# A change to a kernel

A Trainium2 kernel in raw Bass. Each change is traced through the code before it is run; then its result is given, and at the end why.

## The inputs

The reference program's inputs, by name, type and shape:

~~~text
x: float32 [2, 1024, 256]
cond_1024: float32 [2, 256]
L0_cond_Wx: float32 [256, 256]
L0_cond_Wh: float32 [256, 256]
L0_cond_b: float32 [256]
L0_ffn_shared_w1: float32 [1024, 256]
L0_ffn_shared_w2: float32 [256, 1024]
L0_ffn_experts_w1: float32 [8, 1024, 256]
L0_ffn_experts_w2: float32 [8, 256, 1024]
L0_ffn_gate_w: float32 [8, 256]
~~~

## The kernel

This version passes the check below. Parts that the changes do not touch are left out, as marked.

~~~python
from contextlib import ExitStack
import numpy as np
import concourse.bass as bass
from concourse import mybir
F32 = mybir.dt.float32
F16 = mybir.dt.float16
BF16 = mybir.dt.bfloat16
U32 = mybir.dt.uint32
ALU = mybir.AluOpType
ACT = mybir.ActivationFunctionType
AX = mybir.AxisListType
P = 128
B, T, D = 2, 1024, 256
HID = 1024
E = 8
SHARED = 0
TOP = 2
K = D // P
Q = HID // P
NTOK = B * T
C = P // B
L = T // C
COLS = C * B
EXACT_ROUNDS = 2
SPECULATIVE_ROUNDS = 1 + EXACT_ROUNDS
MAX_F16 = 65504.0
TOLERANCE = 2.0 ** -18
EXPECTED_SAME = P * K * (COLS - B)
TILES = NTOK // P
SLOT_TILES = (TOP * NTOK + E * (P - 1)) // P
COMMON_TILES = SLOT_TILES // 4 * 4 + 1
LOOPED = COMMON_TILES // 4 * 4 - 4
ALL_TILES = TILES + SLOT_TILES
META = 4
ROW = D + 16
BANK = 512
BLOCK = 2 * COLS
BLOCKS = NTOK // BLOCK
ARRIVALS = ((0, 1), (1, 2), (2, 4), (4, BLOCKS))
HALVES = HID // BANK
TPB = BANK // P
WCOLS = K * HID + Q * D
MATRIX = WCOLS // 2
CHUNK = BANK
CHUNKS = WCOLS // CHUNK
WIDE = 2 * CHUNK
WIDES = WCOLS // WIDE
FFNS = E + 1
EXPONENT = 14
STATE_SCALE = float(2 ** EXPONENT)
LEAST_MAX = 2.0 ** -40
EXPONENT_MASK = 0x7F800000
SCALE_BITS = float((EXPONENT + 2 * 127) << 23)
UP_UNSCALE = 2.0 ** (-2 * EXPONENT)
HIDDEN_SCALE = 1.0 / D
DOWN_UNSCALE = D * 2.0 ** (-2 * EXPONENT)
RING = 4
SPACE = 2 * K * NTOK + 2 * HID - 512
AHEAD = 2
SORT_FROM = 2
SORT_TILES = TILES // 2
EARLY_WIDES = 6 * WIDES - 1
BOUND_BATCHES = ((0, 2), (2, 3), (3, 4), (4, 5), (5, 6), (6, FFNS))
FOUND_BY_DVE = BOUND_BATCHES[0][1]
WIDE_FINDS_FROM = FOUND_BY_DVE + L // CHUNKS
SPLIT_FROM = 6
LATE_WIDES = BOUND_BATCHES[-1][0] * WIDES
LATE_SPLITS = tuple(range(LATE_WIDES + (3 * n + 1) // 2, LATE_WIDES + (3 * n + 4) // 2) for n in range(TILES - 2 - SPLIT_FROM))
def found_upto(f):
    return (min(f, WIDE_FINDS_FROM) - FOUND_BY_DVE) * CHUNKS + max(f - WIDE_FINDS_FROM, 0) * WIDES
LAST = FFNS - 1
def build(nc, x_cols, x_rows, h0_cols, wx, wh, bias, weights, gate_cols, out):
    ctx = ExitStack()
    with ctx:
        def sb(name, shape, dt=F32):
            return ctx.enter_context(nc.sbuf_tensor(name, shape, dt))
        def sem(name):
            return ctx.enter_context(nc.semaphore(name))
        sorted_rows = nc.dram_tensor("sorted_rows", [SLOT_TILES, P, ROW], F32).ap()
        sorted_slots = sorted_rows.rearrange("t p r -> (t p) r")
        w_slots = sb("w_slots", [P, FFNS * CHUNKS + 2, CHUNK])
        w_split = w_slots[:].rearrange("p s c -> p (s c)").bitcast(F16)
        chunk_bound = sb("chunk_bound", [P, FFNS, CHUNKS])
# ... lines 84 to 88 left out
        tile_scales = sb("tile_scales", [P, ALL_TILES, 3])
        states = sb("states", [P, K, L + 1, COLS])
        space = sb("space", [P, SPACE])
# ... lines 92 to 98 left out
        before = sb("before", [P, P])
# ... lines 100 to 107 left out
        same_count_u = sb("same_count_u", [P, 1], U32)
        x16 = sb("x16", [P, RING, 2, K, P], F16)
        guess = x16[:, 0]
        wh_guess = x16[:, 1].rearrange("p a k n -> p (a k n)").rearrange("p (k n) -> p k n", k=K)
        at = [0]
        def carve(*shape):
            n = int(np.prod(shape))
            v = space[:, at[0]:at[0] + n]
            at[0] += n
            assert at[0] <= SPACE
            if len(shape) == 1:
                return v
            if len(shape) == 2:
                return v.rearrange("p (a b) -> p a b", a=shape[0])
            return v.rearrange("p (a b c) -> p a b c", a=shape[0], b=shape[1])
        hr = carve(RING, ROW)
        hr16 = hr.rearrange("p u r -> p (u r)").bitcast(F16).rearrange("p (u r) -> p u r", u=RING)
        magnitudes = space[:, 0:CHUNK].bitcast(BF16)
        hidden = carve(HID)
        hidden_rows = [v.bitcast(F16).rearrange("p (s n) -> p s n", s=2) for v in (
            recurrence_w[:].rearrange("p a k n -> p (a k n)"), carve(HID))]
        hiddenT = carve(2 * Q * P).bitcast(F16).rearrange("p (b s q n) -> p b s q n", b=2, s=2, q=Q)
        ys = carve(RING, D)
        x_res = carve(2, D)
        slots_u = carve(TILES, TOP).bitcast(U32)
        meta = carve(TILES, META)
        sorted_meta = carve(SLOT_TILES, META)
        expert_of = carve(SLOT_TILES)
        chosen_here = carve(RING)
        expert_u = carve(SLOT_TILES).bitcast(U32)
# ... lines 138 to 143 left out
        drift_ok = hidden[:, n_drift:2 * n_drift].rearrange("p (k n) -> p k n", k=K)
        routing_at = at[0]
        logits = carve(TILES, E)
        best_from = at[0]
        best = carve(TILES, E)
        best_at = carve(TILES, E).bitcast(U32)
        chosen = carve(TOP, TILES)
        gap = carve(TILES)
        half_tanh = carve(TILES)
        onehot = carve(TOP, TILES, E)
        picked = carve(TILES, E)
        earlier = carve(E, TILES)
        per_tile = carve(E, TILES)
        running = carve(E, TILES)
        restart = carve(E, TILES)
        slot_of = carve(E, TILES)
        masked = space[:, best_from:best_from + TOP * TILES * E].rearrange("p (t e) -> p t e", e=E)
        filled = logits.rearrange("p t e -> p (t e)").rearrange("p (e t) -> p e t", e=E)
        tiles_of = carve(E)
        tiles_upto = carve(E)
        base = carve(E)
        slots = carve(TOP, TILES)
        ended = carve(SLOT_TILES, E)
        is_expert = ended
        differs = space[:, routing_at:routing_at + SLOT_TILES - 1]
        scale_parts = space[:, routing_at:routing_at + SLOT_TILES * E].rearrange("p (t e) -> p t e", e=E)
        Z = [[ctx.enter_context(nc.psum_tensor(f"z{p}{m}", [P, BANK], F32)) for m in range(K)] for p in range(2)]
        PY = [ctx.enter_context(nc.psum_tensor(f"py{u}", [P, BANK], F32)) for u in range(2)]
        ahead = [Z[0], Z[1], PY]
        PX, PX1 = (ctx.enter_context(nc.psum_tensor(f"px{u}", [P, BANK], F32)) for u in range(2))
        row_bank = [PX, PX1]
        wx_in, wh_in, x_in = sem("wx_in"), sem("wh_in"), [sem(f"x_in{n}") for n in range(len(ARRIVALS))]
        bias_in, h0_in, gate_in = sem("bias_in"), sem("h0_in"), sem("gate_in")
        w_in = [sem(f"w_in{f}") for f in range(FFNS)]
        bound_ok, found = sem("bound_ok"), sem("found")
        bound_all_ok, split_ok, high_ok = sem("bound_all_ok"), sem("split_ok"), sem("high_ok")
        x_res_in = [sem(f"x_res_in{u}") for u in range(2)]
        xs_in = [sem(f"xs_in{u}") for u in range(RING)]
        consts = sem("consts")
        identity_ok, pad_ok = sem("identity_ok"), sem("pad_ok")
        xproj_mm, xproj_ok = sem("xproj_mm"), sem("xproj_ok")
        start_ok = sem("start_ok")
        z_mm = [sem(f"z_mm{m}") for m in range(K)]
        h_ok = [sem(f"h_ok{k}") for k in range(K)]
        start_ok_general = sem("start_ok_general")
        z_mm_general = [sem(f"z_mm_general{m}") for m in range(K)]
        h_ok_general = [sem(f"h_ok_general{k}") for k in range(K)]
        drift_counted, drift_summed, drift_known = sem("drift_counted"), sem("drift_summed"), sem("drift_known")
        guess_ok = sem("guess_ok")
        x_hi_general, x_lo_general, up_mm_general, logits_general = (
            sem(n) for n in "x_hi_general x_lo_general up_mm_general logits_general".split())
        tiles_ok, tails_ok = sem("tiles_ok"), sem("tails_ok")
        logits_mm, gap_ok, tanh_ok, picked_ok, prefix_mm, prefix_read, routed = (
            sem(n) for n in "logits_mm gap_ok tanh_ok picked_ok prefix_mm prefix_read routed".split())
        chain = sem("chain")
        x_hi_ok, x_lo_ok, up_mm, hidden_ok, h_hi_ok, h_lo_ok, down_mm, y_ok = (
            sem(n) for n in "x_hi_ok x_lo_ok up_mm hidden_ok h_hi_ok h_lo_ok down_mm y_ok".split())
        turned = [[sem(f"turned_{part}{p}") for p in range(2)] for part in ("hi", "lo")]
        row_mm, row_hi, row_ok, row_copied = sem("row_mm"), sem("row_hi"), sem("row_ok"), sem("row_copied")
        sorted_ok = [sem(f"sorted_ok{u}") for u in range(RING)]
        meta_in, idx_ok, idx_step = sem("meta_in"), sem("idx_ok"), sem("idx_step")
        stored = [sem(f"stored{u}") for u in range(RING)]
        added = [sem(f"added{u}") for u in range(RING)]
        padded, padded_out = sem("padded"), sem("padded_out")
        pool_waited, sp_waited, act_waited = sem("pool_waited"), sem("sp_waited"), sem("act_waited")
        block = ctx.enter_context(nc.Block())
        GENERAL_ROUNDS = C - EXACT_ROUNDS
        def outs_of(t):
            return 16 * (t // RING) if t >= RING else None
        def column(k, j):
            return states[:, k, bass.ds(j, 1), :].rearrange("p a n -> p (a n)")
        def weight(f, at, n, part):
            c, start = divmod(at, WIDE)
            return w_split[:, bass.ds(f * (2 * WCOLS) + (2 * c + part) * WIDE + start, n)]
        highs_by_act = [late[0] for late in LATE_SPLITS]
        def wide(c):
            f, m = c // WIDES, c % WIDES // (WIDES // 2)
            high, low = (w_split[:, (2 * c + part) * WIDE:(2 * c + part + 1) * WIDE] for part in range(2))
            return w_slots[:, 2 * c + 2:2 * c + 4].rearrange("p s c -> p (s c)"), high, low, w_scale[:, f, m:m + 1]
        @block.sync
        def _(sp):
# ... lines 225 to 237 left out
            sp.dma_start(sorted_rows.rearrange("t p r -> p t r"),
                         pad_row[:].unsqueeze(1).broadcast_to([P, SLOT_TILES, ROW])).then_inc(padded, 16)
            sp.dma_start(out[NTOK:NTOK + P, :], pad_row[:, 0:D]).then_inc(padded_out, 16)
            x_tiles = x_rows.rearrange("(t p) d -> t p d", p=P)
            out_tiles = out.rearrange("(t p) d -> t p d", p=P)
            def tile_of(dram, t):
                return dram[bass.ds(t, 1), :, :].rearrange("a p d -> (a p) d")
            def store(g):
                u = g % RING
                sp.wait_ge(y_ok, g + 1)
                sp.dma_start(out_tiles[g], ys[:, u]).then_inc(stored[u], 16)
                if g + 2 < TILES:
                    sp.dma_start(x_res[:, u % 2], x_tiles[g + 2]).then_inc(x_res_in[u % 2], 16)
            def turn(g, p):
                for part, ready in ((0, h_hi_ok), (1, h_lo_ok)):
                    sp.wait_ge(ready, g * HALVES + HALVES)
                    sp.sem_inc(sp_waited, 1)
                    if part == 0 and not (isinstance(g, int) and g < AHEAD):
                        sp.wait_ge(down_mm, g - 1)
                        sp.sem_inc(sp_waited, 1)
                    sp.dma_start_transpose(hiddenT[:, p, part], hidden_rows[p][:, part]).then_inc(turned[part][p], 16)
            sorted_x = sorted_rows.rearrange("t p r -> (t p) r").bitcast(F16).rearrange("(t p) r -> t p r", p=P)
            def load(t, u):
                sp.wait_ge(up_mm, (t + (TILES - RING + 1)) * HALVES)
                sp.sem_inc(sp_waited, 1)
                sp.dma_start_transpose(x16[:, u].rearrange("p a k n -> p (a k) n"),
                                       sorted_x[bass.ds(t, 1), :, 0:2 * D].rearrange("a p d -> (a p) d")).then_inc(xs_in[u], 16)
            def load_meta(start, tiles):
                sp.dma_start(sorted_meta[:, bass.ds(start, tiles)],
                             sorted_rows[bass.ds(start, tiles), :, D:D + META].rearrange("t p r -> p t r")).then_inc(meta_in, 16)
            for g in range(TILES):
                turn(g, g % 2)
                if g == 0:
                    sp.wait_ge(up_mm, 3 * HALVES)
                    for n in range(2):
                        sp.dma_start(x_res[:, n], x_tiles[n]).then_inc(x_res_in[n], 16)
                if g > AHEAD:
                    store(g - AHEAD - 1)
                if g == TILES - 3:
                    for u in range(RING):
                        sp.wait_ge(sorted_ok[u], 16 * TOP * TILES // RING)
                    load(0, 0)
                    load(1, 1)
                    load_meta(0, 2 * RING)
                elif g > TILES - 3:
                    load(g - TILES + RING, g - TILES + RING)
            for t in range(RING):
# ... lines 285 to 288 left out
            with sp.Fori(1, LOOPED // RING) as i:
                for u in range(RING):
                    turn(i * RING + (TILES + u), u % 2)
                    load(i * RING + (RING + u), u)
                    if u == 0:
                        sp.wait_ge(idx_ok, i + 1)
                        sp.sem_inc(sp_waited, 1)
                        load_meta(i * RING + RING, RING)
            for t in range(LOOPED, COMMON_TILES):
# ... lines 298 to 310 left out
        def _(pool):
            nc.gpsimd.memset(identity[:], 0.0).then_inc(identity_ok, 1)
            nc.gpsimd.memset(before[:], 1.0).then_inc(identity_ok, 1)
            nc.gpsimd.memset(pad_row[:], 0.0).then_inc(pad_ok, 1)
            nc.gpsimd.memset(ones[:], 1.0).then_inc(consts, 1)
            pool.wait_ge(identity_ok, 2)
            nc.gpsimd.affine_select(out=identity[:], in_=identity[:], compare_op=ALU.not_equal, fill=1.0,
                                    base=0, pattern=[[-1, P]], channel_multiplier=1).then_inc(identity_ok, 1)
# ... lines 319 to 325 left out
            nc.gpsimd.iota(iota_outs[:], pattern=[[16, SLOT_TILES // RING + 1], [0, RING]], base=0,
                           channel_multiplier=0, allow_small_or_imprecise_dtypes=True).then_inc(consts, 1)
            pool.wait_ge(pad_ok, 1)
            nc.gpsimd.iota(pad_row[:, D:D + 1], pattern=[[1, 1]], base=NTOK, channel_multiplier=1,
                           allow_small_or_imprecise_dtypes=True).then_inc(pad_ok, 2)
            def waited(semaphore, value):
                pool.wait_ge(semaphore, value)
                pool.sem_inc(pool_waited, 1)
            def reduce_bounds(n):
                start, end = BOUND_BATCHES[n]
                if n == 0:
                    pool.wait_ge(bound_ok, 2)
                else:
                    pool.wait_ge(found, found_upto(end))
                nc.gpsimd.partition_all_reduce(chunk_bound_all[:, start:end].rearrange("p f c -> p (f c)"),
                                               chunk_bound[:, start:end].rearrange("p f c -> p (f c)"),
                                               P, bass.bass_isa.ReduceOp.max).then_inc(bound_all_ok, 1)
            for n in range(len(BOUND_BATCHES) - 1):
                reduce_bounds(n)
            reduce_bounds(len(BOUND_BATCHES) - 1)
            nc.gpsimd.memset(hr[:, :, D + META:ROW], 0.0).then_inc(tails_ok, 1)
            pool.wait_ge(routed, 1)
            def label(t):
                nc.gpsimd.tensor_copy(hr[:, t % RING, D:D + META], meta[:, t]).then_inc(row_copied, 1)
            for t in range(RING):
                label(t)
            pool.wait_ge(padded, 16)
            pool.wait_ge(tails_ok, 1)
            for t in range(TILES):
                pool.wait_ge(row_copied, t + 1)
                waited(row_ok, t + 1)
                for k in range(TOP):
                    nc.gpsimd.indirect_dma_start(
                        out=sorted_slots, out_offset=bass.IndirectOffsetOnAxis(slots_u[:, t, k:k + 1], 0),
                        in_=hr[:, t % RING], in_offset=None).then_inc(sorted_ok[t % RING], 16)
                if 1 <= t and t - 1 + RING < TILES:
                    waited(sorted_ok[(t - 1) % RING], 16 * TOP * ((t - 1) // RING + 1))
                    label(t - 1 + RING)
            pool.wait_ge(tiles_ok, 1)
            used = pool.value_load(used_u[0:1, 0:1], min_val=1, max_val=SLOT_TILES)
            def add(t):
                u = t % RING
                waited(idx_ok, t // RING + 1)
                if 1 <= t <= RING:
                    waited(added[(t - 1) % RING], outs_of(t + 3))
                elif t:
                    neighbour = pool.value_load(neighbour_out[0:1, t:t + 1], min_val=16, max_val=outs_of(SLOT_TILES + RING))
                    waited(added[(t - 1) % RING], neighbour)
                if t >= 2:
                    waited(added[(t - 2) % RING], outs_of(t + 2))
                waited(y_ok, t + (TILES + 1))
                nc.gpsimd.indirect_dma_start(
                    out=out, out_offset=bass.IndirectOffsetOnAxis(token_idx[:, t:t + 1], 0),
                    in_=ys[:, u], in_offset=None, compute_op=ALU.add).then_inc(added[u], 16)
            def all_added(end):
                for t in range(end - RING, end):
                    pool.wait_ge(added[t % RING], outs_of(t + RING))
            pool.wait_ge(padded_out, 16)
            for u in range(RING):
                pool.wait_ge(stored[u], 16 * TILES // RING)
            for t in range(COMMON_TILES):
                add(t)
# ... lines 388 to 393 left out
        def _(dve):
            links = [0]
            def link(instruction):
                links[0] += 1
                instruction.then_inc(chain, 1)
                dve.wait_ge(chain, links[0])
# ... lines 400 to 406 left out
            def next_start(h, count, started):
                for k in range(K):
                    dve.wait_ge(h[k], count)
                nc.vector.tensor_copy(states[:, :, 0, B:COLS], states[:, :, L, 0:COLS - B]).then_inc(started, 1)
            def find_largest(f):
                dve.wait_ge(w_in[f], 16)
                return nc.vector.tensor_reduce(chunk_bound[:, f], w_slots[:, f * CHUNKS + 2:(f + 1) * CHUNKS + 2],
                                               AX.X, ALU.max, apply_absolute_value=True)
# ... lines 415 to 429 left out
            def split(c, high_by_act=False):
                whole, high, low, scale = wide(c)
                if c:
                    dve.wait_ge(split_ok, c)
                if high_by_act:
                    dve.wait_ge(high_ok, highs_by_act.index(c) + 1)
                else:
                    link(nc.vector.tensor_scalar(high, whole, scale, None, ALU.mult))
                nc.vector.scalar_tensor_tensor(low, whole, scale, high, ALU.mult, ALU.subtract).then_inc(split_ok, 1)
            def split_upto(end):
                for c in range(split_done[0], end):
                    split(c)
                split_done[0] = end
# ... lines 443 to 450 left out
            for n in range(1, len(BOUND_BATCHES) - 1):
                find_scales(n)
                split_upto(min(BOUND_BATCHES[n][1] * WIDES, EARLY_WIDES))
            def states_low(g, ready=x_hi_ok, done=x_lo_ok):
                dve.wait_ge(ready, g + 1)
                nc.vector.scalar_tensor_tensor(x16[:, g % RING, 1], states[:, :, g + 1], STATE_SCALE, x16[:, g % RING, 0],
                                               ALU.mult, ALU.subtract).then_inc(done, 1)
            for g in range(2):
                states_low(g)
# ... lines 460 to 462 left out
            link(nc.vector.tensor_mul(drift_ok, drift, drift))
            link(nc.vector.tensor_scalar(drift, drift_ok, TOLERANCE ** 2, None, ALU.is_le))
            nc.vector.tensor_reduce(same_count[:], drift, AX.XY, ALU.add).then_inc(drift_counted, 1)
            dve.wait_ge(drift_summed, 1)
            nc.vector.tensor_copy(same_count_u[:], PY[0][:, 0:1]).then_inc(drift_known, 1)
            dve.wait_ge(drift_known, 1)
            same = dve.value_load(same_count_u[0:1, 0:1], min_val=0, max_val=EXPECTED_SAME)
# ... lines 470 to 474 left out
                    states_low(g, x_hi_general, x_lo_general)
                dve.wait_ge(logits_general, 1)
            dve.engine_nop()
            def hidden_low(g, p, n, h):
                dve.wait_ge(h_hi_ok, g * HALVES + (h + 1))
                if h == 0 and n is not None:
                    dve.wait_ge(turned[1][p], n)
                half = slice(h * BANK, (h + 1) * BANK)
                nc.vector.scalar_tensor_tensor(
                    hidden_rows[p][:, 1, half], hidden[:, half],
                    tile_scales[:, bass.ds(g, 1), 1:2].rearrange("p a n -> p (a n)"),
                    hidden_rows[p][:, 0, half], ALU.mult, ALU.subtract).then_inc(h_lo_ok, 1)
            def row_low(t):
                dve.wait_ge(row_hi, t + 1)
                nc.vector.scalar_tensor_tensor(hr16[:, t % RING, D:2 * D], row_bank[t % 2][:, 0:D], STATE_SCALE,
                                               hr16[:, t % RING, 0:D], ALU.mult, ALU.subtract).then_inc(row_ok, 1)
            def shared_y(g):
                u = g % RING
                dve.wait_ge(x_res_in[u % 2], 16 * (g // 2 + 1))
                if g >= RING:
                    dve.wait_ge(stored[u], 16 * (g // RING))
                dve.wait_ge(down_mm, g + 1)
                nc.vector.scalar_tensor_tensor(ys[:, u], PY[u % 2][:, 0:D], tile_scales[:, g, 2:3], x_res[:, u % 2],
                                               ALU.mult, ALU.add).then_inc(y_ok, 1)
            def index(n, arrived, tiles=RING):
                def column(source, j):
                    return source[:, bass.ds(n * RING, tiles), j:j + 1].rearrange("p t a -> p (t a)")
                def here(source):
                    return source[:, bass.ds(n * RING, tiles)]
                gate = chosen_here[:, 0:tiles]
                dve.wait_ge(meta_in, arrived)
                nc.vector.tensor_copy(here(token_idx), column(sorted_meta, 0))
                nc.vector.tensor_tensor(gate, column(sorted_meta, 3), here(expert_of), ALU.is_equal).then_inc(idx_step, 1)
                dve.wait_ge(idx_step, n * 3 + 1)
                nc.vector.tensor_mul(gate, gate, column(sorted_meta, 2)).then_inc(idx_step, 1)
                dve.wait_ge(idx_step, n * 3 + 2)
                nc.vector.tensor_add(gate, gate, column(sorted_meta, 1)).then_inc(idx_step, 1)
                dve.wait_ge(idx_step, n * 3 + 3)
                nc.vector.tensor_mul(here(y_scale), gate, tile_scales[:, bass.ds(n * RING + TILES, tiles), 2:3].rearrange(
                    "p t a -> p (t a)")).then_inc(idx_ok, 1)
            def route_gap():
                dve.wait_ge(logits_mm, 1)
                link(nc.vector.tensor_copy(logits, PX[:, 0:TILES * E].rearrange("p (t e) -> p t e", e=E)))
                for t in range(TILES):
                    last = nc.vector.max(best[:, t], logits[:, t])
                link(last)
                nc.vector.tensor_sub(gap, best[:, :, 1], best[:, :, 0]).then_inc(gap_ok, 1)
            def route_best():
                for t in range(TILES):
                    last = nc.vector.max_index(best_at[:, t], best[:, t], logits[:, t])
                link(last)
            def route_choice():
# ... lines 527 to 534 left out
                link(last)
                nc.vector.tensor_add(picked, onehot[:, 0], onehot[:, 1]).then_inc(picked_ok, 1)
                link(nc.vector.memset(restart, 1.0))
                link(nc.vector.memset(restart[:, :, 0:1], 0.0))
            def route_gates():
                dve.wait_ge(tanh_ok, 1)
                nc.vector.tensor_copy(meta[:, :, 0], token_no[:])
                nc.vector.tensor_scalar(meta[:, :, 1], half_tanh, 0.5, 0.5, ALU.mult, ALU.add)
                nc.vector.tensor_scalar_mul(meta[:, :, 2], half_tanh, -1.0)
                nc.vector.tensor_copy(meta[:, :, 3], chosen[:, 0])
            def route_slots():
# ... lines 546 to 550 left out
                flat = lambda v: v.rearrange("p e t -> p (e t)")
                link(nc.vector.tensor_tensor_scan(flat(running), flat(restart), flat(per_tile), 0.0, ALU.mult, ALU.add))
                link(nc.vector.tensor_tensor(filled, running[:, :, TILES - 1:TILES].broadcast_to([P, E, TILES]),
                                             iota_full[:].unsqueeze(1).broadcast_to([P, E, TILES]), ALU.is_gt))
                link(nc.vector.tensor_reduce(tiles_of, filled, AX.X, ALU.add))
                link(nc.vector.tensor_tensor_scan(tiles_upto, ones[:, 0:E], tiles_of, 0.0, ALU.mult, ALU.add))
                nc.vector.tensor_copy(used_u, tiles_upto[:, E - 1:E])
            def route_rows():
# ... lines 559 to 561 left out
                link(nc.vector.tensor_scalar_mul(tiles_upto, base, float(P)))
                link(nc.vector.tensor_sub(slot_of, running, per_tile))
                link(nc.vector.tensor_add(slot_of, slot_of, earlier))
                link(nc.vector.tensor_add(slot_of, slot_of, tiles_upto.unsqueeze(2).broadcast_to([P, E, TILES])))
                for k in range(TOP):
                    last = nc.vector.tensor_mul(masked[:, k * TILES:(k + 1) * TILES], onehot[:, k], slot_of.rearrange("p e t -> p t e"))
                link(last)
                link(nc.vector.tensor_reduce(slots.rearrange("p k t -> p (k t)"), masked, AX.X, ALU.add))
                for k in range(TOP):
                    last = nc.vector.tensor_copy(slots_u[:, :, k], slots[:, k])
                last.then_inc(routed, 1)
            def route_tiles():
                link(nc.vector.tensor_reduce(expert_of, ended, AX.X, ALU.add))
                link(nc.vector.tensor_tensor(differs, expert_of[:, 1:SLOT_TILES], expert_of[:, 0:SLOT_TILES - 1], ALU.not_equal))
                link(nc.vector.scalar_tensor_tensor(differs, expert_of[:, 1:SLOT_TILES], float(E), differs, ALU.is_ge, ALU.max))
                dve.wait_ge(consts, 7)
                nc.vector.scalar_tensor_tensor(neighbour_out[:, 1:SLOT_TILES], differs, 16.0, iota_outs[:, 0:SLOT_TILES - 1],
                                               ALU.mult, ALU.add)
                link(nc.vector.tensor_scalar_min(expert_of, expert_of, float(E - 1)))
                nc.vector.tensor_scalar_add(expert_u, expert_of, 1.0)
                link(nc.vector.tensor_tensor(is_expert, expert_of.unsqueeze(2).broadcast_to([P, SLOT_TILES, E]),
                                             iota_e[:].unsqueeze(1).broadcast_to([P, SLOT_TILES, E]), ALU.is_equal))
            def route_scales():
                for n in range(3):
                    link(nc.vector.tensor_mul(scale_parts, is_expert,
                                              ffn_scales[:, n, 1:FFNS].unsqueeze(1).broadcast_to([P, SLOT_TILES, E])))
                    last = nc.vector.tensor_reduce(tile_scales[:, TILES:ALL_TILES, n], scale_parts, AX.X, ALU.add)
                    if n < 2:
                        link(last)
                last.then_inc(tiles_ok, 1)
            route_gap()
            states_low(2)
# ... lines 594 to 627 left out
            def expert(t, u, n):
                hidden_low(t + TILES, u % 2, n, 0)
                hidden_low(t + TILES, u % 2, n, 1)
# ... lines 631 to 650 left out
        def _(act):
# ... lines 652 to 654 left out
            def project_out(i, m):
                act.wait_ge(xproj_mm, i * K + m + 1)
                nc.scalar.activation(xproj[:, m, i * BLOCK:(i + 1) * BLOCK], ahead[i % 3][m][:, 0:BLOCK], ACT.Identity,
                                     bias=bias_sb[:, m:m + 1]).then_inc(xproj_ok, 1)
# ... lines 659 to 668 left out
            def find_bound(c, n):
                nc.scalar.activation(magnitudes[:, 0:n * CHUNK], w_slots[:, bass.ds(c + 2, n), :].rearrange("p a c -> p (a c)"), ACT.Abs,
                                     accum_out=chunk_bound[:].rearrange("p f c -> p (f c)")[:, bass.ds(c, 1)]).then_inc(found, 1)
            def find_last(c):
                find_bound(LAST * CHUNKS + 2 * c, 2)
            def next_start(r, ends):
                for k in range(K):
                    act.wait_ge(h_ok[k], r * L)
                act.sem_inc(act_waited, 1)
                nc.scalar.copy(states[:, :, 0, B:COLS], ends[:, :, 0:COLS - B]).then_inc(start_ok, 1)
            def step_pair(z, h, r, i, p, find_at=None, chunks=1, starts_next=False):
                for u in range(2):
                    for m in range(K):
                        act.wait_ge(z[m], i * 2 + (r * L + u + 1))
                        nc.scalar.activation(column(m, i * 2 + u + 1), Z[p][m][:, u * COLS:(u + 1) * COLS], ACT.Tanh).then_inc(h[m], 1)
                    if starts_next and u == 1:
                        next_start(r + 1, states[:, :, L])
                    if find_at is not None:
                        act.wait_ge(h[0], i * 2 + (r * L + u + 1))
                        find_bound(i * (2 * chunks) + (find_at + u * chunks), chunks)
            def shared_rows(g, done):
                nc.scalar.mul(x16[:, g % RING, 0], states[:, :, g + 1], STATE_SCALE).then_inc(done, 1)
            next_start(1, guess[:, L % 2])
            for r in range(1, SPECULATIVE_ROUNDS):
# ... lines 693 to 718 left out
            with act.If(same != EXPECTED_SAME):
# ... lines 720 to 725 left out
                for g in range(2):
                    shared_rows(g, x_hi_general)
                act.wait_ge(up_mm_general, 2 * HALVES)
            def tile_scale(g, n):
                return tile_scales[:, bass.ds(g, 1), n:n + 1].rearrange("p a n -> p (a n)")
            def hidden_half(g, p, n, h):
                act.wait_ge(up_mm, g * HALVES + (h + 1))
                if not (isinstance(g, int) and g == 0):
                    act.wait_ge(h_lo_ok, (g - 1) * HALVES + (h + 1))
                act.sem_inc(act_waited, 1)
                half = slice(h * BANK, (h + 1) * BANK)
                nc.scalar.activation(hidden[:, half], Z[p][h][:], ACT.Silu, scale=tile_scale(g, 0)).then_inc(hidden_ok, 1)
                act.wait_ge(hidden_ok, g * HALVES + (h + 1))
                if h == 0 and n is not None:
                    act.wait_ge(turned[0][p], n)
                act.sem_inc(act_waited, 1)
                nc.scalar.mul(hidden_rows[p][:, 0, half], hidden[:, half], tile_scale(g, 1)).then_inc(h_hi_ok, 1)
            def sort_row(t):
                act.wait_ge(row_mm, t + 1)
                if t >= RING:
                    act.wait_ge(sorted_ok[t % RING], 16 * TOP * (t // RING))
                nc.scalar.mul(hr16[:, t % RING, 0:D], row_bank[t % 2][:, 0:D], STATE_SCALE).then_inc(row_hi, 1)
            def sorted_y(t, u, outs, indexed):
                act.wait_ge(down_mm, t + (TILES + 1))
                if outs is None:
                    act.wait_ge(stored[u], 16 * TILES // RING)
                else:
                    act.wait_ge(added[u], outs)
                act.sem_inc(act_waited, 1)
                act.wait_ge(idx_ok, indexed)
                nc.scalar.mul(ys[:, u], PY[u % 2][:, 0:D], y_scale[:, bass.ds(t, 1)]).then_inc(y_ok, 1)
            act.wait_ge(split_ok, 1)
            hidden_half(0, 0, None, 0)
            shared_rows(2, x_hi_ok)
            hidden_half(0, 0, None, 1)
            act.wait_ge(gap_ok, 1)
            nc.scalar.activation(half_tanh, gap, ACT.Tanh, scale=0.5).then_inc(tanh_ok, 1)
            for g in range(1, TILES):
# ... lines 764 to 769 left out
                elif g + 1 == TILES:
                    act.wait_ge(tiles_ok, 1)
                if sorting:
                    sort_row(row)
# ... lines 774 to 780 left out
                if SPLIT_FROM <= g < TILES - 2:
                    c = highs_by_act[g - SPLIT_FROM]
                    whole, high, low, scale = wide(c)
                    act.wait_ge(split_ok, c)
                    nc.scalar.mul(high, whole, scale).then_inc(high_ok, 1)
            def expert(t, u, n, outs, indexed):
                hidden_half(t + TILES, u % 2, n, 0)
                hidden_half(t + TILES, u % 2, n, 1)
                if not (isinstance(t, int) and t < AHEAD):
                    if isinstance(t, int) and t == AHEAD:
                        act.wait_ge(y_ok, TILES)
                    sorted_y(t - AHEAD, (u - AHEAD) % RING, outs, indexed)
# ... lines 793 to 810 left out
        def _(pe):
            pe.wait_ge(wx_in, 16)
            def project(i, m):
                for n, (start, end) in enumerate(ARRIVALS):
                    if i == start:
                        pe.wait_ge(x_in[n], 16)
                if i >= 3:
                    pe.wait_ge(h_ok[m], 2 * (i - 2))
                for k in range(K):
                    last = nc.tensor.matmul(ahead[i % 3][m][:, 0:BLOCK], wx_sb[:, k, m * P:(m + 1) * P],
                                            xT[:, k, i * BLOCK:(i + 1) * BLOCK], start=k == 0, stop=k == K - 1)
                last.then_inc(xproj_mm, 1)
            def guess_step(i, u):
                if u == 0:
                    pe.wait_ge(xproj_ok, (i + 1) * K)
                if i or u:
                    for k in range(K):
                        pe.wait_ge(h_ok[k], i * 2 + u)
                for k in range(K):
                    for m in range(K):
                        last = nc.tensor.matmul(ahead[i % 3][m][:, u * COLS:(u + 1) * COLS], wh_guess[:, k, m * P:(m + 1) * P],
                                                guess[:, u, k], start=False, stop=k == K - 1, skip_group_check=True)
                        if k == K - 1:
                            last.then_inc(z_mm[m], 1)
# ... lines 835 to 846 left out
            def inject(p, i, m):
                nc.tensor.matmul(Z[p][m][:, 0:BLOCK], identity[:], xproj[:, m, bass.ds(i * BLOCK, BLOCK)],
                                 start=True, stop=True)
            def inject_first():
                for m in range(K):
                    inject(0, 0, m)
            def router(start, end):
                for t in range(start, end):
                    for k in range(K):
                        last = nc.tensor.matmul(PX[:, t * E:(t + 1) * E], states[:, k, t + 1], gate_sb[:, k],
                                                start=k == 0, stop=k == K - 1)
                return last
            def up_half(u, f, h, done):
                for k in range(K):
                    for x_part, part in ((0, 0), (0, 1), (1, 0)):
                        last = nc.tensor.matmul(Z[u % 2][h][:], x16[:, u, x_part, k], weight(f, k * HID + h * BANK, BANK, part),
                                                start=k == 0 and x_part == 0 and part == 0,
                                                stop=k == K - 1 and x_part == 1)
                last.then_inc(done, 1)
# ... lines 866 to 881 left out
            def round_(z, h, r):
                for i in range(2):
                    pair(z, h, r, i, i, first=i == 0)
                with pe.Fori(1, L // 4 - 1) as j:
                    for p in range(2):
                        pair(z, h, r, j * 2 + p, p)
                for i in range(L // 2 - 2, L // 2):
                    pair(z, h, r, i, i % 2, final=i == L // 2 - 1)
# ... lines 890 to 900 left out
            router(TILES - 1, TILES).then_inc(logits_mm, 1)
            pe.wait_ge(split_ok, WIDES)
            pe.wait_ge(x_hi_ok, 1)
            pe.wait_ge(x_lo_ok, 1)
            up_half(0, SHARED, 0, up_mm)
            pe.wait_ge(drift_counted, 1)
            pe.wait_ge(consts, 6)
            nc.tensor.matmul(PY[0][:, 0:1], ones[:], same_count[:], start=True, stop=True).then_inc(drift_summed, 1)
            up_half(0, SHARED, 1, up_mm)
            pe.wait_ge(x_hi_ok, 2)
# ... lines 911 to 915 left out
            with pe.If(same != EXPECTED_SAME):
                pe.wait_ge(up_mm, 2 * HALVES)
                with pe.Fori(0, GENERAL_ROUNDS) as r:
                    inject_first()
# ... lines 920 to 926 left out
                for p in range(2):
                    for h in range(HALVES):
                        up_half(p, SHARED, h, up_mm_general)
            def up(g, u, f, arrived=None):
                if arrived is None:
                    pe.wait_ge(x_hi_ok, g + 1)
                    pe.wait_ge(x_lo_ok, g + 1)
                else:
                    pe.wait_ge(xs_in[u], arrived)
                if not (isinstance(g, int) and g < AHEAD):
                    pe.wait_ge(hidden_ok, (g - 1) * HALVES)
                for h in range(HALVES):
                    up_half(u, f, h, up_mm)
            def prefix_sums():
                pe.wait_ge(picked_ok, 1)
                for n, m in enumerate((before, ones)):
                    last = nc.tensor.matmul(PX[:, (n + 1) * P:(n + 2) * P], m[:], picked.rearrange("p t e -> p (t e)"),
                                            start=True, stop=True)
                last.then_inc(prefix_mm, 1)
            def down(g, p, n, f):
                if not (isinstance(g, int) and g < 2):
                    pe.wait_ge(y_ok, g - 1)
                for low in range(2):
                    if low and isinstance(g, int) and g == 0:
                        prefix_sums()
                    pe.wait_ge(turned[low][p], n)
                    for q in range(Q):
                        for part in range(1 if low else 2):
                            last = nc.tensor.matmul(PY[p][:, 0:D], hiddenT[:, p, low, q], weight(f, MATRIX + q * D, D, part),
                                                    start=q == 0 and not low and part == 0,
                                                    stop=q == Q - 1 and low == 1)
                last.then_inc(down_mm, 1)
            def rows(t):
                if t >= 2:
                    pe.wait_ge(row_ok, t - 1)
                for k in range(K):
                    last = nc.tensor.transpose(row_bank[t % 2][:, k * P:(k + 1) * P], states[:, k, t + 1], identity[:])
                last.then_inc(row_mm, 1)
            def expert(t):
                return pe.value_load(expert_u[0:1, bass.ds(t, 1)], min_val=1, max_val=E)
            for g in range(TILES):
# ... lines 968 to 972 left out
                if g + AHEAD == TILES:
                    pe.wait_ge(split_ok, FFNS * WIDES)
                    pe.wait_ge(tiles_ok, 1)
                if g + AHEAD < TILES:
                    up(g + AHEAD, (g + AHEAD) % RING, SHARED)
# ... lines 978 to 982 left out
            def iteration(t, u, n, arrived, up_next=True):
                if up_next:
                    up(TILES + t + AHEAD, (u + AHEAD) % RING, expert(t + AHEAD), arrived)
                down(TILES + t, u % 2, n, expert(t))
# ... lines 987 to 998 left out
def kernel(**inputs):
# ... lines 1000 to 1021 left out
    for name, v in laid.items():
        arrays[name] = _np.ascontiguousarray(v)
        args.append(nc.dram_tensor(name, v.shape, _mybir.dt.from_np(v.dtype), kind="ExternalInput").ap())
    rows = NTOK + P
    args.append(nc.dram_tensor("out", (rows, D), F32, kind="ExternalOutput").ap())
# ... lines 1027 to 1031 left out
~~~

## The check

Each version is built for the chip and then run in the instruction-level simulator with its race detector on. The run must end, and the outputs must be finite and agree with the reference within bounds. A version can fail by a data race, a semaphore race, a deadlock, NaN or inf, wrong values, a read of memory that it has not written, or a refusal by the build. The simulator fills memory that was never written with NaN and refuses most reads of bytes that still belong to an earlier tile. The race detector takes semaphore waits and drains, with what follows from them, as order. Queue order serves between TensorE's matmuls and transposes, except in the row-tile case below; on another engine it does not order a compute instruction's write after an earlier compute instruction's read, whatever the distance. It also counts as data races, when nothing orders them, two engines on one PSUM bank and 32-partition quadrant, reads included; two matmuls from different row tiles of one tiling mode into one bank and quadrant; and two Pool instructions in which different Q7 cores both read or both write the same 16 partitions, the cores being counted from each operand's start partition. A wait on an engine's compute instruction covers its earlier compute instructions. Most reads of SBUF or PSUM bytes last written under another tensor's name are refused, padding included.

## Change 1, to the kernel above

~~~diff
--- before.py
+++ after.py
@@ -32,7 +32,8 @@
 LOOPED = COMMON_TILES // 4 * 4 - 4
 ALL_TILES = TILES + SLOT_TILES
 META = 4
-ROW = D + 16
+ROW = D + META
+SORT_RING = 8
 BANK = 512
 BLOCK = 2 * COLS
 BLOCKS = NTOK // BLOCK
@@ -59,7 +60,7 @@
 AHEAD = 2
 SORT_FROM = 2
 SORT_TILES = TILES // 2
-EARLY_WIDES = 6 * WIDES - 1
+EARLY_WIDES = 6 * WIDES - 2
 BOUND_BATCHES = ((0, 2), (2, 3), (3, 4), (4, 5), (5, 6), (6, FFNS))
 FOUND_BY_DVE = BOUND_BATCHES[0][1]
 WIDE_FINDS_FROM = FOUND_BY_DVE + L // CHUNKS
@@ -120,15 +121,26 @@
             if len(shape) == 2:
                 return v.rearrange("p (a b) -> p a b", a=shape[0])
             return v.rearrange("p (a b c) -> p a b c", a=shape[0], b=shape[1])
-        hr = carve(RING, ROW)
-        hr16 = hr.rearrange("p u r -> p (u r)").bitcast(F16).rearrange("p (u r) -> p u r", u=RING)
-        magnitudes = space[:, 0:CHUNK].bitcast(BF16)
+        hr = carve(SORT_RING, ROW)
+        hr16 = hr.rearrange("p u r -> p (u r)").bitcast(F16).rearrange("p (u r) -> p u r", u=SORT_RING)
+        after_rows = at[0]
+        at[0] = RING * ROW
+        onehot = carve(TOP, TILES, E)
+        picked = carve(TILES, E)
+        earlier = carve(E, TILES)
+        per_tile = carve(E, TILES)
+        running = carve(E, TILES)
+        restart = carve(E, TILES)
+        slot_of = carve(E, TILES)
+        assert at[0] <= after_rows
+        at[0] = after_rows
+        ys = carve(RING, D)
+        magnitudes = ys[:, 2:4].rearrange("p u d -> p (u d)").bitcast(BF16)
         hidden = carve(HID)
         hidden_rows = [v.bitcast(F16).rearrange("p (s n) -> p s n", s=2) for v in (
             recurrence_w[:].rearrange("p a k n -> p (a k n)"), carve(HID))]
         hiddenT = carve(2 * Q * P).bitcast(F16).rearrange("p (b s q n) -> p b s q n", b=2, s=2, q=Q)
-        ys = carve(RING, D)
-        x_res = carve(2, D)
+        x_res = carve(RING, D)
         slots_u = carve(TILES, TOP).bitcast(U32)
         meta = carve(TILES, META)
         sorted_meta = carve(SLOT_TILES, META)
@@ -150,13 +162,6 @@
         chosen = carve(TOP, TILES)
         gap = carve(TILES)
         half_tanh = carve(TILES)
-        onehot = carve(TOP, TILES, E)
-        picked = carve(TILES, E)
-        earlier = carve(E, TILES)
-        per_tile = carve(E, TILES)
-        running = carve(E, TILES)
-        restart = carve(E, TILES)
-        slot_of = carve(E, TILES)
         masked = space[:, best_from:best_from + TOP * TILES * E].rearrange("p (t e) -> p t e", e=E)
         filled = logits.rearrange("p t e -> p (t e)").rearrange("p (e t) -> p e t", e=E)
         tiles_of = carve(E)
@@ -177,7 +182,7 @@
         w_in = [sem(f"w_in{f}") for f in range(FFNS)]
         bound_ok, found = sem("bound_ok"), sem("found")
         bound_all_ok, split_ok, high_ok = sem("bound_all_ok"), sem("split_ok"), sem("high_ok")
-        x_res_in = [sem(f"x_res_in{u}") for u in range(2)]
+        x_res_in = [sem(f"x_res_in{u}") for u in range(RING)]
         xs_in = [sem(f"xs_in{u}") for u in range(RING)]
         consts = sem("consts")
         identity_ok, pad_ok = sem("identity_ok"), sem("pad_ok")
@@ -192,15 +197,15 @@
         guess_ok = sem("guess_ok")
         x_hi_general, x_lo_general, up_mm_general, logits_general = (
             sem(n) for n in "x_hi_general x_lo_general up_mm_general logits_general".split())
-        tiles_ok, tails_ok = sem("tiles_ok"), sem("tails_ok")
+        tiles_ok = sem("tiles_ok")
         logits_mm, gap_ok, tanh_ok, picked_ok, prefix_mm, prefix_read, routed = (
             sem(n) for n in "logits_mm gap_ok tanh_ok picked_ok prefix_mm prefix_read routed".split())
         chain = sem("chain")
         x_hi_ok, x_lo_ok, up_mm, hidden_ok, h_hi_ok, h_lo_ok, down_mm, y_ok = (
             sem(n) for n in "x_hi_ok x_lo_ok up_mm hidden_ok h_hi_ok h_lo_ok down_mm y_ok".split())
-        turned = [[sem(f"turned_{part}{p}") for p in range(2)] for part in ("hi", "lo")]
+        turned = [sem(f"turned{p}") for p in range(2)]
         row_mm, row_hi, row_ok, row_copied = sem("row_mm"), sem("row_hi"), sem("row_ok"), sem("row_copied")
-        sorted_ok = [sem(f"sorted_ok{u}") for u in range(RING)]
+        sorted_ok = [sem(f"sorted_ok{u}") for u in range(SORT_RING)]
         meta_in, idx_ok, idx_step = sem("meta_in"), sem("idx_ok"), sem("idx_step")
         stored = [sem(f"stored{u}") for u in range(RING)]
         added = [sem(f"added{u}") for u in range(RING)]
@@ -246,16 +251,16 @@
                 u = g % RING
                 sp.wait_ge(y_ok, g + 1)
                 sp.dma_start(out_tiles[g], ys[:, u]).then_inc(stored[u], 16)
-                if g + 2 < TILES:
-                    sp.dma_start(x_res[:, u % 2], x_tiles[g + 2]).then_inc(x_res_in[u % 2], 16)
+                if g + RING < TILES:
+                    sp.dma_start(x_res[:, u], x_tiles[g + RING]).then_inc(x_res_in[u], 16)
             def turn(g, p):
-                for part, ready in ((0, h_hi_ok), (1, h_lo_ok)):
-                    sp.wait_ge(ready, g * HALVES + HALVES)
+                sp.wait_ge(h_lo_ok, g * HALVES + HALVES)
+                sp.sem_inc(sp_waited, 1)
+                if not (isinstance(g, int) and g < AHEAD):
+                    sp.wait_ge(down_mm, g - 1)
                     sp.sem_inc(sp_waited, 1)
-                    if part == 0 and not (isinstance(g, int) and g < AHEAD):
-                        sp.wait_ge(down_mm, g - 1)
-                        sp.sem_inc(sp_waited, 1)
-                    sp.dma_start_transpose(hiddenT[:, p, part], hidden_rows[p][:, part]).then_inc(turned[part][p], 16)
+                sp.dma_start_transpose(hiddenT[:, p].rearrange("p s q n -> p (s q) n"),
+                                       hidden_rows[p].rearrange("p s n -> p (s n)")).then_inc(turned[p], 16)
             sorted_x = sorted_rows.rearrange("t p r -> (t p) r").bitcast(F16).rearrange("(t p) r -> t p r", p=P)
             def load(t, u):
                 sp.wait_ge(up_mm, (t + (TILES - RING + 1)) * HALVES)
@@ -269,13 +274,13 @@
                 turn(g, g % 2)
                 if g == 0:
                     sp.wait_ge(up_mm, 3 * HALVES)
-                    for n in range(2):
+                    for n in range(RING):
                         sp.dma_start(x_res[:, n], x_tiles[n]).then_inc(x_res_in[n], 16)
                 if g > AHEAD:
                     store(g - AHEAD - 1)
                 if g == TILES - 3:
-                    for u in range(RING):
-                        sp.wait_ge(sorted_ok[u], 16 * TOP * TILES // RING)
+                    for u in range(SORT_RING):
+                        sp.wait_ge(sorted_ok[u], 16 * TOP * TILES // SORT_RING)
                     load(0, 0)
                     load(1, 1)
                     load_meta(0, 2 * RING)
@@ -343,24 +348,20 @@
             for n in range(len(BOUND_BATCHES) - 1):
                 reduce_bounds(n)
             reduce_bounds(len(BOUND_BATCHES) - 1)
-            nc.gpsimd.memset(hr[:, :, D + META:ROW], 0.0).then_inc(tails_ok, 1)
             pool.wait_ge(routed, 1)
-            def label(t):
-                nc.gpsimd.tensor_copy(hr[:, t % RING, D:D + META], meta[:, t]).then_inc(row_copied, 1)
-            for t in range(RING):
-                label(t)
             pool.wait_ge(padded, 16)
-            pool.wait_ge(tails_ok, 1)
             for t in range(TILES):
-                pool.wait_ge(row_copied, t + 1)
+                if t >= SORT_RING:
+                    pool.wait_ge(row_copied, t - SORT_RING + 1)
                 waited(row_ok, t + 1)
                 for k in range(TOP):
                     nc.gpsimd.indirect_dma_start(
                         out=sorted_slots, out_offset=bass.IndirectOffsetOnAxis(slots_u[:, t, k:k + 1], 0),
-                        in_=hr[:, t % RING], in_offset=None).then_inc(sorted_ok[t % RING], 16)
-                if 1 <= t and t - 1 + RING < TILES:
-                    waited(sorted_ok[(t - 1) % RING], 16 * TOP * ((t - 1) // RING + 1))
-                    label(t - 1 + RING)
+                        in_=hr[:, t % SORT_RING], in_offset=None).then_inc(sorted_ok[t % SORT_RING], 16)
+                if RING <= t < TILES - RING:
+                    u = t - RING
+                    waited(sorted_ok[u], 16 * TOP)
+                    nc.gpsimd.tensor_copy(hr[:, u, D:ROW], meta[:, u + SORT_RING]).then_inc(row_copied, 1)
             pool.wait_ge(tiles_ok, 1)
             used = pool.value_load(used_u[0:1, 0:1], min_val=1, max_val=SLOT_TILES)
             def add(t):
@@ -478,7 +479,7 @@
             def hidden_low(g, p, n, h):
                 dve.wait_ge(h_hi_ok, g * HALVES + (h + 1))
                 if h == 0 and n is not None:
-                    dve.wait_ge(turned[1][p], n)
+                    dve.wait_ge(turned[p], n)
                 half = slice(h * BANK, (h + 1) * BANK)
                 nc.vector.scalar_tensor_tensor(
                     hidden_rows[p][:, 1, half], hidden[:, half],
@@ -486,15 +487,15 @@
                     hidden_rows[p][:, 0, half], ALU.mult, ALU.subtract).then_inc(h_lo_ok, 1)
             def row_low(t):
                 dve.wait_ge(row_hi, t + 1)
-                nc.vector.scalar_tensor_tensor(hr16[:, t % RING, D:2 * D], row_bank[t % 2][:, 0:D], STATE_SCALE,
-                                               hr16[:, t % RING, 0:D], ALU.mult, ALU.subtract).then_inc(row_ok, 1)
+                nc.vector.scalar_tensor_tensor(hr16[:, t % SORT_RING, D:2 * D], row_bank[t % 2][:, 0:D], STATE_SCALE,
+                                               hr16[:, t % SORT_RING, 0:D], ALU.mult, ALU.subtract).then_inc(row_ok, 1)
             def shared_y(g):
                 u = g % RING
-                dve.wait_ge(x_res_in[u % 2], 16 * (g // 2 + 1))
+                dve.wait_ge(x_res_in[u], 16 * (g // RING + 1))
                 if g >= RING:
                     dve.wait_ge(stored[u], 16 * (g // RING))
                 dve.wait_ge(down_mm, g + 1)
-                nc.vector.scalar_tensor_tensor(ys[:, u], PY[u % 2][:, 0:D], tile_scales[:, g, 2:3], x_res[:, u % 2],
+                nc.vector.scalar_tensor_tensor(ys[:, u], PY[u % 2][:, 0:D], tile_scales[:, g, 2:3], x_res[:, u],
                                                ALU.mult, ALU.add).then_inc(y_ok, 1)
             def index(n, arrived, tiles=RING):
                 def column(source, j):
@@ -566,6 +567,7 @@
                 for k in range(TOP):
                     last = nc.vector.tensor_mul(masked[:, k * TILES:(k + 1) * TILES], onehot[:, k], slot_of.rearrange("p e t -> p t e"))
                 link(last)
+                nc.vector.tensor_copy(hr[:, :, D:ROW], meta[:, 0:SORT_RING])
                 link(nc.vector.tensor_reduce(slots.rearrange("p k t -> p (k t)"), masked, AX.X, ALU.add))
                 for k in range(TOP):
                     last = nc.vector.tensor_copy(slots_u[:, :, k], slots[:, k])
@@ -737,14 +739,16 @@
                 nc.scalar.activation(hidden[:, half], Z[p][h][:], ACT.Silu, scale=tile_scale(g, 0)).then_inc(hidden_ok, 1)
                 act.wait_ge(hidden_ok, g * HALVES + (h + 1))
                 if h == 0 and n is not None:
-                    act.wait_ge(turned[0][p], n)
+                    act.wait_ge(turned[p], n)
                 act.sem_inc(act_waited, 1)
                 nc.scalar.mul(hidden_rows[p][:, 0, half], hidden[:, half], tile_scale(g, 1)).then_inc(h_hi_ok, 1)
             def sort_row(t):
                 act.wait_ge(row_mm, t + 1)
-                if t >= RING:
-                    act.wait_ge(sorted_ok[t % RING], 16 * TOP * (t // RING))
-                nc.scalar.mul(hr16[:, t % RING, 0:D], row_bank[t % 2][:, 0:D], STATE_SCALE).then_inc(row_hi, 1)
+                if t == RING:
+                    act.wait_ge(routed, 1)
+                if t >= SORT_RING:
+                    act.wait_ge(sorted_ok[t % SORT_RING], 16 * TOP)
+                nc.scalar.mul(hr16[:, t % SORT_RING, 0:D], row_bank[t % 2][:, 0:D], STATE_SCALE).then_inc(row_hi, 1)
             def sorted_y(t, u, outs, indexed):
                 act.wait_ge(down_mm, t + (TILES + 1))
                 if outs is None:
@@ -946,10 +950,10 @@
             def down(g, p, n, f):
                 if not (isinstance(g, int) and g < 2):
                     pe.wait_ge(y_ok, g - 1)
+                pe.wait_ge(turned[p], n)
                 for low in range(2):
                     if low and isinstance(g, int) and g == 0:
                         prefix_sums()
-                    pe.wait_ge(turned[low][p], n)
                     for q in range(Q):
                         for part in range(1 if low else 2):
                             last = nc.tensor.matmul(PY[p][:, 0:D], hiddenT[:, p, low, q], weight(f, MATRIX + q * D, D, part),
~~~

### Trace

1. The hunks, in order.
- `ROW` 272 → 260; `SORT_RING = 8` is new.
- `EARLY_WIDES` 23 → 22.
- Carving: `hr` has 8 slots. `onehot` … `slot_of` lie over its upper slots. `ys` moves before `hidden`, `magnitudes` lies in `ys[:, 2:4]`, `x_res` has 4 slots, and the old carves go.
- Semaphores: `x_res_in` 2 → 4, `tails_ok` gone, `turned` 4 → 2, `sorted_ok` 4 → 8.
- SP: `x_res` prefetch distance 4, one transpose per `turn`, and new `sorted_ok` totals.
- Pool: the tail memset and `label` are replaced by a late `tensor_copy` for tiles 8..15.
- DVE: `turned[p]`, ring 8 in `row_low`, `x_res[:, u]`, and a new copy of `meta` into `hr`.
- ACT: `turned[p]`, and `sort_row` with a `routed` wait.
- PE: `down` waits once, before both parts.

2. Space, in fp32 elements. TILES=16, SLOT_TILES=39, SPACE=8192+2048-512=9728. `hr` is 8·260=2080. The overlay starts at 1040 and takes 256+6·128=1024, ending at 2064 ≤ 2080, so the assert holds. Next come `ys` to 3104, `hidden` 4128, `hidden_rows[1]` 5152, `hiddenT` 7200, `x_res` 8224, `slots_u` 8256, `meta` 8320, `sorted_meta` 8476, `expert_of` 8515, `chosen_here` 8519, `expert_u` 8558. The routing part adds 448+368=816, giving 9374. Lines 138 to 143 are left out; 354 elements (1416 bytes) remain for them. Names such as `token_idx`, `y_scale` and `neighbour_out` need about 39 each, so a fit is likely but not proven.

3. Alignment for the transposes. `hidden_rows[1]` starts at byte 16512 = 516·32 and `hiddenT` at 20608 = 644·32. The Trainium skill's DMA page asks for 32-byte SBUF alignment, 2-byte elements and a partition count that is a multiple of 16; all hold relative to `space`. Does the smaller `pad_row` shift later tensors off 32 bytes? `same_count_u` is 4 bytes wide and is declared right before `x16`, already a transpose destination, so alignment does not rest on the widths of earlier tensors.

4. The merged transpose. Source `[128, (s n)=2048]` F16 goes to `[128, (s q)=16, 128]`. Block j=s·8+q receives columns 128j.., the same map as two separate calls. Is the high part complete? SP waits only `h_lo_ok >= 2g+2`, but each `hidden_low` first waits `h_hi_ok >= 2g+h+1`, so high writes come before. Overwriting `hiddenT[:, p]` waits `down_mm >= g-1`, that is, `down(g-2)` finished. `turned[p]` still gains 16 per turn, so the unchanged `n` values fit. ACT and DVE both wait on it before reusing `hidden_rows[p]`.

5. Can the single wait in `down(0)` form a cycle? Previously `prefix_sums()` ran before the low-part wait; now `prefix_mm` needs `turned[0]`, hence `hidden_low(0)` for both halves. ACT produces both high halves before `act.wait_ge(gap_ok, 1)`, so ACT does not block it. The DVE order of `hidden_low(0, …)` against the `prefix_mm` wait is in lines 594 to 627 and `route_slots`, left out. If the prefix wait came first, there would be a deadlock. Nothing printed shows that, and such an order would also hold ACT at `hidden_half(1)`, which waits `h_lo_ok >= 1`. This remains a risk, not a finding.

6. Overlay of routing data on `hr` slots 4..7 (1040..2080). Rows 0..3 use 0..1040 only. ACT's first write above is `sort_row(4)`, after `act.wait_ge(routed, 1)`. `routed` comes after the DVE reads of `onehot`, `slot_of`, `per_tile` and `running`. PE reads `picked` before `prefix_mm`, which routing consumes. Could the new `routed` wait block ACT? The old `sort_row(4)` waited `sorted_ok[0] >= 32`, which already required `routed`, so the new wait is weaker.

7. The DVE copy `hr[:, :, D:ROW] <- meta[:, 0:SORT_RING]`. Both are [128, 8, 4] fp32. It hits 1296..1300 (`picked`), 1556..1560 (`per_tile`), 1816..1820 (`restart`) and 2076..2080. `link(last)` precedes it and covers all masked products and earlier readers; afterwards `route_rows` uses only `masked`, `slots` and `slots_u`. Is `meta` visible? `route_gates` does not link its writes, and the engine's DRAIN alone is no guarantee. However, `route_rows` has linked instructions before the copy, and those waits cover earlier DVE work, if `route_gates` ran first. The old Pool `label` read `meta` after `routed`, which required that same placement. `routed` also covers the copy.

8. Pool loop. t=0..3: wait `row_ok`, issue two scatters. t=4: scatter slot 4, wait `sorted_ok[0] >= 32`, copy `meta[:, 8]`, `row_copied`=1. t=8: needs `row_copied >= 1`, present. t=11: copies for u=7, `row_copied`=8. t=15 needs 8, present. ACT `sort_row(8..15)` waits 32 on the same semaphore, the full sum of two DMAs, as the Trainium skill's DMA page requires. The next increments on that semaphore come only after `row_ok`, hence after that wait. SP waits 16·2·16/8=64 each.

9. The removed tail memset. A row now holds 256 fp32 of F16 pairs plus four meta values: 260 of 260 are written. `pad_row` fills the same width. `load` takes F16 columns 0..511 and `load_meta` 256..259, both inside.

10. `x_res`. Four loads start at g=0 after `up_mm >= 6`. `store(0)` in SP trip 3 waits `y_ok >= 1` and loads tile 4 into slot 0; `shared_y(4)` waits `x_res_in[0] >= 32`. The last refill is `store(11)` for tile 15, whose wait is 64 on slot 3. The overwrite follows the reader because `y_ok` is that reader's own increment.

11. `magnitudes` now covers 2592..3104, 512 fp32 = 1024 BF16, wide enough for two chunks. Its first other writer is `shared_y(2)` on DVE, after `down_mm >= 3`, which follows ACT's high halves of tile 2. The calls of `find_last` are left out. Formerly the scratch lay over `hr` slots 0 and 1, which `sort_row(0)` fills, so those calls belong before sorting. Drift data moves to 3104..3608, clear of it. Where `xT` and `xproj` lie is left out; the matmuls reading `xT` finish before the rounds start.

12. `EARLY_WIDES=22` leaves wides 22 and 23 for later. `LATE_SPLITS` still runs 24..35 without a gap. The call that splits the remainder is left out; with `split_upto(...)` it absorbs one more, while a hard single `split` would stall on `split_ok`.

13. Weighing. No printed line gives a certain fault. The riskiest new access is the overlay of `hr` slots 4..7, closed by `act.wait_ge(routed, 1)` at `t == RING` and the DVE `link(last)`. What remains are the unseen DVE order around `prefix_mm`, the unseen late split, and the unseen carves. The forecast is that the version passes, with deadlock as the main alternative.

Verdict before the run: it passes the check (chance of passing: 77 in 100).

### Result

The version passed the check. It also gave the right result on a Trainium2 chip.

## Why change 1 passed

A near version failed with a data race:

~~~text
RaceCondition: Single-core race (core 0)
WRITE(space) without proper synchronization with prior op WRITE(space) which is Activation instruction #169, but this WRITE is only synchronized with Activation instructions through #168.
Prior Instruction I-2836 : ACT Activation wait:S[found]>=35 out=[dt.bfloat16@space_set:[[19456, 128], [1, 1024]], dt.float32@chunk_bound_set+70:[[72, 128], [1, 1]]] in=[dt.float32@w_slots_set+36864:[[37888, 128], [1, 1024]], 0, 1, 0] func=ActivationFunctionType.Abs  update:S[found]++1
Current Instruction I-1690 : DVE TensorCopy wait:S[chain]>=68 out=[dt.float32@space_set+256:[[9728, 128], [260, 8], [1, 4]]] in=[dt.float32@space_set+8256:[[9728, 128], [1, 32]]] 
~~~

From that version to this one:

~~~diff
--- before.py
+++ after.py
@@ -135,10 +135,10 @@
         assert at[0] <= after_rows
         at[0] = after_rows
-        magnitudes = space[:, 0:CHUNK].bitcast(BF16)
+        ys = carve(RING, D)
+        magnitudes = ys[:, 2:4].rearrange("p u d -> p (u d)").bitcast(BF16)
         hidden = carve(HID)
         hidden_rows = [v.bitcast(F16).rearrange("p (s n) -> p s n", s=2) for v in (
             recurrence_w[:].rearrange("p a k n -> p (a k n)"), carve(HID))]
         hiddenT = carve(2 * Q * P).bitcast(F16).rearrange("p (b s q n) -> p b s q n", b=2, s=2, q=Q)
-        ys = carve(RING, D)
         x_res = carve(RING, D)
         slots_u = carve(TILES, TOP).bitcast(U32)
~~~

The tightest point is the scratch `magnitudes`. The change makes DVE write the labels itself: `nc.vector.tensor_copy(hr[:, :, D:ROW], meta[:, 0:SORT_RING])`. That copy waits only on `chain`, which says nothing of ACT's last bound searches.

The near version kept `magnitudes` at `space[:, 0:CHUNK]`, elements 0 to 511. The message shows `find_last` (I-2836, 1024 bfloat16 at offset 0) against this copy (I-1690, offset 256, step 260, 8 by 4). They meet in 256 to 259, slot 0's label; slot 1's starts at 516. The copy is ordered only behind ACT #168, and the search is #169.

In the passing kernel before the change, Pool wrote the labels. It first waited in `reduce_bounds` on `found_upto(end)`, which covers every search. The change moves that write to DVE, outside that wait.

Here `ys = carve(RING, D)` and `magnitudes = ys[:, 2:4]...` put the scratch at 2592 to 3103, past `hr`, which ends at 2080. Its next writer is `shared_y(2)`, after `dve.wait_ge(down_mm, g + 1)`. Before it DVE has also waited in `hidden_low` on `h_hi_ok` for tiles 3 and 4, whose high halves ACT writes after its last search; the `down_mm` wait alone leads only to ACT's high halves of tile 2.

The deciding rule, from the check and message: a write needs a wait covering the other engine's earlier write.

The trace in hindsight. The forecast was right. Step 11 came nearest: it placed the scratch at 2592 to 3104 and named `shared_y(2)` behind `down_mm`. One detail of step 11 is false: the old scratch did reach slots 0 and 1, but `sort_row(0)` writes only the first half of a row in slot 0, and slot 1 belongs to `sort_row(1)`. Step 7 listed only the copy's hits in slots 4 to 7 and omitted 256 to 259, so the hazard the move removes was never stated, and step 13 ranked the overlay as riskiest instead. Steps 2, 5, 11 and 12 rested partly on left-out lines; step 3 inferred alignment from declaration order. The passing result settles the carve fit, the DVE order around `prefix_mm`, and the late split. The chip's right result supports the transpose alignment there.

To carry over. When a write moves from one engine to another, list the waits the old engine had passed, and check every scratch view aliasing the written bytes, each strided piece included, for a writer those waits used to cover.
